# A change to a kernel

A Trainium2 kernel in Tile for eight cores. Each change is traced through the code before it is run; then its result is given, and at the end why.

## The inputs

From the reference program:

~~~python
kernel_name = 'mk_seq_postln_d1_jaxref_r8_c81600'
~~~

The reference program's inputs, by name, type and shape, before any split over the cores:

~~~text
L0_attn_x: bfloat16 [32, 256, 128]
L0_attn_Wq: bfloat16 [512, 128]
L0_attn_Wk: bfloat16 [512, 128]
L0_attn_Wv: bfloat16 [1024, 128]
L0_ffn_w1_w: bfloat16 [512, 128]
L0_ffn_w1_s: bfloat16 [512]
L0_ffn_w2_w: bfloat16 [512, 128]
L0_ffn_w2_s: bfloat16 [512]
L0_ffn_h1_w: bfloat16 [512, 512]
L0_ffn_h1_s: bfloat16 [512]
L0_ffn_h2_w: bfloat16 [512, 512]
L0_ffn_h2_s: bfloat16 [512]
L0_ffn_w3_w: bfloat16 [128, 512]
L0_ffn_w3_s: bfloat16 [128]
~~~

## The kernel

This version passes the check below.

~~~python
from concourse import bass, mybir
from concourse.libnrt import (
    PhysicalAddress,
    get_dma_mask_from_physical,
    logical_to_physical_core_id,
)
from concourse.masks import make_identity
AF = mybir.ActivationFunctionType
ALU = mybir.AluOpType
BF = mybir.dt.bfloat16
F32 = mybir.dt.float32
ET = mybir.EngineType
B, H, EPS = 4, 8, 1e-5
GROUPS = ((0, 1, 2), (3, 4, 5), (6, 7))
BANK = 2048
WARM = 18
ORDER = """
QK_0_0_0/v/0 QK_0_0_3/v/1 QK_0_1_0/s/2 QK_0_1_3/s/3 QK_0_0_1/v/4 FH_0_2/-/ V_0_1_1/v/5 S_1_0/-/6 S_0_0/-/0 V_3_0_1/v/2
QK_0_1_1/v/4 QK_0_0_2/s/3 V_0_1_0/s/5 QK_0_1_2/v/2 V_0_0_0/v/6 QK_1_0_1/v/7 V_1_1_1/s/4 S_0_1/-/0 S_0_2/-/2
QK_1_1_1/v/5 V_0_0_1/s/6 QK_1_1_2/v/4 V_1_1_0/v/7 PP_0_0/-/0 S_0_3/-/4 S_1_2/-/2 PP_0_1/-/6 V_1_0_1/s/0 PP_0_2/-/4
PS_0_0/-/ PS_0_1/-/ PS_0_2/-/ V_2_0_1/s/1 S_1_3/-/2 S_1_1/-/6 V_1_0_0/v/0 V_2_0_0/v/1 QK_1_0_2/v/4 V_3_1_0/s/5
PP_1_2/-/2 PS_0_3/-/ QK_1_1_0/s/0 QK_1_0_0/v/1 S_3_1/-/6 FH_0_1/-/ PP_1_1/-/4 S_2_2/-/2 S_2_1/-/6 V_2_1_0/s/0 LNA_0/-/
PS_1_1/-/ V_3_1_1/v/1 PP_1_0/-/4 PS_1_0/-/ LNB_0/-/ V_2_1_1/s/2 S_2_0/-/6 S_3_0/-/0 PS_1_2/-/ QK_1_0_3/v/3 PP_2_1/-/4
X1T_0/s/2 PS_1_3/-/ PP_2_0/-/6 L0_0_1/-/3,2 V_3_0_0/s/0 QK_1_1_3/s/1 FH_0_0/-/ S_3_2/-/4 LNA_1/-/ FH_0_3/-/ PS_2_0/-/
PP_3_0/-/6 S_3_3/-/0 PP_3_1/-/2 LNB_1/-/ L0_0_0/-/4,5 S_2_3/-/0 FH_1_3/-/ PP_3_2/-/6 HS_3_0/-/2 X1T_1/s/3 PP_2_2/-/0
HS_2_0/-/4 L0_1_1/-/3,5 FH_1_2/-/ HS_3_1/-/ L0_1_0/-/6,7 PS_2_1/-/ HS_3_2/-/ H1_0_1/-/0 FH_1_0/-/ FH_1_1/-/ LNA_3/-/
FLAG/-/ H1_0_0/-/3 HS_2_1/-/ LNA_2/-/ LNB_3/-/ H1_1_0/-/5 FLAGPE/-/3 FLAGV/-/ LNB_2/-/ H1_1_1/-/1 X1T_3/v/5 IF/-/
H2_0_0/-/6 X1T_2/v/7 L0_3_1/-/0,1 H2_0_1/-/2 L0_2_0/-/3,4 L0_2_1/-/5,0 L0_3_0/-/7,2 H2_1_1/-/1 FW3/-/ L3_0/-/3
H2_1_0/-/6 H1_2_1/-/4 L3_1/-/5 LNC_0/-/ H1_2_0/-/2 H1_3_1/-/4 H2_2_1/-/1 H1_3_0/-/2 LNC_1/-/ H2_2_0/-/4 LND_0/-/
H2J_0_1/-/0 H2J_0_0/-/1 L3_2/-/7 H2J_1_1/-/4 H2J_1_0/-/6 L3J_0/-/3 L3J_1/-/4 LND_1/-/ GA_0/-/ LNC_2/-/ LNCJ_0/-/
LNCJ_1/-/ LND_2/-/ GA_1/-/ LNDJ_0/-/ GA_2/-/ LNDJ_1/-/ GA_3/-/
"""
HEADSUM = (4, 4, 1, 0)
def input_shard_spec():
    return {"L0_attn_x": (("core_a", "core_b", "hbm"), None, None)}
def kernel(tc, ins, outs):
    nc = tc.nc
    out = outs[0]
    x = ins["L0_attn_x"]
    with (
        tc.sbuf_pool(name="const", bufs=1) as cp,
        tc.sbuf_pool(name="work", bufs=2) as wp,
        tc.sbuf_pool(name="pt", bufs=6) as pp,
        tc.psum_pool(name="psum", bufs=1) as ps,
    ):
        uid = [0]
        def bank(b, shape, dt=F32):
            uid[0] += 1
            return ps.tile(shape, dt, name=f"ps{uid[0]}", tag=f"ps{uid[0]}", offset=b * BANK)
        xT = cp.tile([128, B, 256], BF, name="xT")
        xn = cp.tile([128, B, 2, 128], BF, name="xn")
        wqn = cp.tile([128, 4, 128], BF, name="wqn")
        wkn = cp.tile([128, 4, 128], BF, name="wkn")
        wqT = cp.tile([128, 512], BF, name="wqT")
        wkT = cp.tile([128, 512], BF, name="wkT")
        wvT = cp.tile([128, 8, 128], BF, name="wvT")
        wr = [cp.tile([128, 512], BF, name="w1r"), cp.tile([128, 512], BF, name="w2r")]
        hr = [cp.tile([128, 4, 512], BF, name="h1r"), cp.tile([128, 4, 512], BF, name="h2r")]
        w3r = cp.tile([128, 4, 128], BF, name="w3r")
        w1T = cp.tile([128, 512], BF, name="w1T")
        w2T = cp.tile([128, 512], BF, name="w2T")
        h1T = cp.tile([128, 4, 512], BF, name="h1T")
        h2T = cp.tile([128, 4, 512], BF, name="h2T")
        w3T = cp.tile([128, 4, 128], BF, name="w3T")
        srow = [cp.tile([128, n], BF, name=f"srow{i}") for i, n in enumerate((512, 512, 512, 512, 128))]
        def dmaT(o, i):
            nc.sync.dma_start(out=o, in_=i, transpose=True)
        nc.sync.dma_start(out=wqn[:], in_=ins["L0_attn_Wq"].rearrange("(p c) d -> p c d", c=4))
        nc.scalar.dma_start(out=wkn[:], in_=ins["L0_attn_Wk"].rearrange("(p c) d -> p c d", c=4))
        dmaT(xT[:, 0:2].rearrange("d b n -> d (b n)"), x[0:2].rearrange("b n d -> (b n) d"))
        dmaT(wvT[:].rearrange("i c d -> i (c d)"), ins["L0_attn_Wv"][:, :])
        dmaT(xT[:, 2:4].rearrange("d b n -> d (b n)"), x[2:4].rearrange("b n d -> (b n) d"))
        ident = cp.tile([128, 128], BF, name="ident")
        make_identity(nc, ident[:])
        kc = cp.tile([128, 4, 2], F32, name="kc")
        nc.gpsimd.memset(kc[:, :, 0:1], EPS)
        nc.gpsimd.memset(kc[:, :, 1:2], -0.5)
        ones = cp.tile([128, 1], BF, name="ones")
        nc.gpsimd.memset(ones[:], 1.0)
        V = cp.tile([128, B, 2, 8, 129], BF, name="V")
        nc.gpsimd.memset(V[:, :, :, :, 128:129].rearrange("p b m h o -> p (b m h) o"), 1.0)
        nc.sync.dma_start(out=xn[:], in_=x.rearrange("b (p j) d -> p b j d", p=128))
        for i, n in enumerate(("w1", "w2", "h1", "h2", "w3")):
            sn = ins[f"L0_ffn_{n}_s"]
            nc.sync.dma_start(out=srow[i][:], in_=sn.rearrange("(a o) -> a o", a=1).to_broadcast([128, sn.shape[0]]))
        dmaT(wr[0][:], ins["L0_ffn_w1_w"][:, :])
        dmaT(wr[1][:], ins["L0_ffn_w2_w"][:, :])
        for i, n in enumerate(("h1", "h2")):
            dmaT(hr[i][:], ins[f"L0_ffn_{n}_w"][:, :])
        dmaT(w3r[:], ins["L0_ffn_w3_w"][:, :])
        g = nc.gpsimd
        def fold_w():
            g.tensor_tensor(out=w1T[:], in0=wr[0][:], in1=srow[0][:], op=ALU.mult)
            g.tensor_tensor(out=w2T[:], in0=wr[1][:], in1=srow[1][:], op=ALU.mult)
        def fold_h(i, ic):
            g.tensor_tensor(out=(h1T, h2T)[i][:, ic, :], in0=hr[i][:, ic, :], in1=srow[2 + i][:], op=ALU.mult)
        def fold_w3():
            g.tensor_tensor(out=w3T[:], in0=w3r[:], in1=srow[4][:].unsqueeze(1).to_broadcast([128, 4, 128]), op=ALU.mult)
        def evac(o, i, eng):
            if eng == "v":
                nc.vector.tensor_copy(out=o, in_=i)
            else:
                nc.scalar.copy(out=o, in_=i)
        QT = cp.tile([128, 4, B, 256], BF, name="QT")
        KT = cp.tile([128, 4, B, 256], BF, name="KT")
        x1 = cp.tile([128, B, 2, 128], BF, name="x1")
        x1T = cp.tile([128, B, 2, 128], BF, name="x1T")
        y = cp.tile([128, B, 2, 128], BF, name="y")
        recv = cp.tile([128, 7, B, 256], BF, name="recv")
        R = cp.tile([128, B, 2, 8, 1], F32, name="R")
        def fl(t):
            return t.rearrange("p b j d -> p (b j) d")
        def fl2(t):
            return t.rearrange("p b j d -> p (b j d)")
        def xq(half):
            return xT[:, 2 * half : 2 * half + 2, :].rearrange("d b (p j) -> d b j p", j=2)
        def xk(half):
            return xT[:, 2 * half : 2 * half + 2, :].rearrange("d b n -> d (b n)")
        def qk1(w, half, c, eng, bk):
            wT, dst = ((wqT, QT), (wkT, KT))[w]
            t = bank(bk, [128, 512])
            nc.tensor.matmul(t[:], lhsT=wT[:, 128 * c : 128 * c + 128], rhs=(xk, xq)[w == 0](half), start=True, stop=True)
            evac(dst[:, c, 2 * half : 2 * half + 2].rearrange("p b n -> p (b n)"), t[:], eng)
        def v1(b, mb, k, eng, bk):
            t = bank(bk, [128, 4, 128])
            nc.tensor.matmul(t[:].rearrange("p c d -> p (c d)"), lhsT=xT[:, b, 128 * mb : 128 * mb + 128],
                             rhs=wvT[:, 4 * k : 4 * k + 4].rearrange("p c d -> p (c d)"), start=True, stop=True)
            evac(V[:, b, mb, 4 * k : 4 * k + 4, 0:128], t[:], eng)
        def ln_stats(srcs):
            n = len(srcs)
            st = wp.tile([128, 4, 6], F32, tag="st", name="st", bufs=4)
            mv = wp.tile([128, 4, 2], F32, tag="mv", name="mv", bufs=4)
            rs = wp.tile([128, 4, 1], F32, tag="rs", name="rs", bufs=4)
            for j in range(n):
                nc.vector.bn_stats(out=st[:, j, :], in_=srcs[j])
            for j in range(n):
                nc.vector.bn_aggr(out=mv[:, j, :], in_=st[:, j, :])
            nc.gpsimd.tensor_tensor(out=rs[:, 0:n], in0=mv[:, 0:n, 1:2], in1=kc[:, 0:n, 0:1], op=ALU.add)
            nc.gpsimd.tensor_tensor(out=rs[:, 0:n], in0=rs[:, 0:n], in1=kc[:, 0:n, 1:2], op=ALU.pow)
            return mv, rs
        def ln_apply(srcs, dsts, mv, rs):
            for j in range(len(srcs)):
                nc.vector.tensor_scalar(out=dsts[j], in0=srcs[j], scalar1=mv[:, j, 0:1], scalar2=rs[:, j],
                                        op0=ALU.subtract, op1=ALU.mult)
        pts, zs, accs, lns = {}, {}, {}, {}
        def scores(b, c, bk):
            t = bank(bk, [128, 2, 2, 256])
            for mb in range(2):
                for hh in range(2):
                    sl = slice(64 * hh, 64 * hh + 64)
                    nc.tensor.matmul(t[:, hh, mb, :], lhsT=KT[sl, c, b, 128 * mb : 128 * mb + 128],
                                     rhs=QT[sl, c, b, :], start=True, stop=True)
            pt = pp.tile([128, 2, 2, 256], BF, tag="pt", name="pt")
            nc.scalar.activation(out=pt[:], in_=t[:], func=AF.Exp)
            pts[b, c] = pt
        def pv(b, gi, bk):
            g = GROUPS[gi]
            n = len(g)
            if b not in zs:
                zs[b] = wp.tile([128, 2, 8, 128], BF, tag="z", name="z", bufs=3)
            t = bank(bk, [128, 2, 512])
            for nb in range(2):
                for s, h in enumerate(g):
                    for mb in range(2):
                        nc.tensor.matmul(t[:, nb, 129 * s : 129 * s + 129],
                                         lhsT=pts[b, h // 2][:, h % 2, mb, 128 * nb : 128 * nb + 128],
                                         rhs=V[:, b, mb, h, :], start=(mb == 0), stop=(mb == 1))
            o = t[:, :, 0 : 129 * n].rearrange("p b (s d) -> p b s d", d=129)
            r = R[:, b, :, g[0] : g[0] + n]
            nc.vector.reciprocal(out=r, in_=o[:, :, :, 128:129])
            nc.vector.tensor_tensor(out=zs[b][:, :, g[0] : g[0] + n, :], in0=o[:, :, :, 0:128],
                                    in1=r.to_broadcast([128, 2, n, 128]), op=ALU.mult)
        zps = {}
        def poolsum(b, i):
            z, g = zs[b], nc.gpsimd
            if HEADSUM[b] == 1:
                if b not in zps:
                    zps[b] = wp.tile([128, 2, 4, 128], BF, tag="zp", name="zp")
                g.tensor_tensor(out=zps[b][:, :, 2 * i : 2 * i + 2], in0=z[:, :, 4 * i : 4 * i + 2], in1=z[:, :, 4 * i + 2 : 4 * i + 4], op=ALU.add)
                return
            if b not in zps:
                zps[b] = wp.tile([128, 2, 4, 128], F32, tag="zq", name="zq")
            q = zps[b]
            if i < 2:
                g.tensor_tensor(out=q[:, :, 2 * i : 2 * i + 2], in0=z[:, :, 4 * i : 4 * i + 2], in1=z[:, :, 4 * i + 2 : 4 * i + 4], op=ALU.add)
            elif i == 2:
                g.tensor_tensor(out=q[:, :, 0:2], in0=q[:, :, 0:2], in1=q[:, :, 2:4], op=ALU.add)
            else:
                a = wp.tile([128, 2, 128], F32, tag="acc", name="acc")
                g.tensor_tensor(out=a[:], in0=q[:, :, 0, :], in1=q[:, :, 1, :], op=ALU.add)
                g.tensor_tensor(out=a[:], in0=a[:], in1=xn[:, b], op=ALU.add)
                accs[b] = a
        def headsum(b, gi, bk=None):
            if gi == 0:
                accs[b] = bank(bk, [128, 2, 128])
                nc.tensor.matmul(accs[b][:], lhsT=ident[:], rhs=xn[:, b], start=True, stop=False)
            if HEADSUM[b] == 1:
                parts, end = [zps[b][:, :, k, :] for k in (2 * gi, 2 * gi + 1)], gi == 1
            else:
                parts, end = [zs[b][:, :, h, :] for h in GROUPS[gi]], gi == 2
            for k, z in enumerate(parts):
                nc.tensor.matmul(accs[b][:], lhsT=ident[:], rhs=z, start=False, stop=(end and k == len(parts) - 1))
        def acc(b):
            return [accs[b][:, j, :] for j in range(2)]
        def ln1_a(b):
            lns[b] = ln_stats(acc(b))
        def ln1_b(b):
            ln_apply(acc(b), [x1[:, b, j, :] for j in range(2)], *lns[b])
        g0 = [wp.tile([128, 4, 512], BF, tag="g0", name=f"g0{i}") for i in range(2)]
        g1 = [wp.tile([128, 4, 512], BF, tag="g1", name=f"g1{i}") for i in range(2)]
        g2 = [wp.tile([128, 4, 512], BF, tag="g2", name=f"g2{i}") for i in range(2)]
        def x1t(b, eng, bk):
            t = bank(bk, [128, 2, 128], BF)
            for j in range(2):
                nc.tensor.transpose(t[:, j, :], x1[:, b, j, :], ident[:])
            evac(x1T[:, b], t[:], eng)
        def l0(b, c, banks):
            rhs = x1T[:, b].rearrange("p j d -> p (j d)")
            ta = bank(banks[0], [128, 2, 256])
            tb = bank(banks[1], [128, 2, 256])
            for t, w in ((ta, w1T), (tb, w2T)):
                for k in range(2):
                    o = 128 * (2 * c + k)
                    nc.tensor.matmul(t[:, k, :], lhsT=w[:, o : o + 128], rhs=rhs, start=True, stop=True)
            th = wp.tile([128, 2, 256], F32, tag="th", name="th", bufs=3)
            nc.scalar.activation(out=th[:], in_=ta[:], func=AF.Tanh, scale=0.5)
            sl = wp.tile([128, 2, 256], F32, tag="sl", name="sl", bufs=3)
            nc.vector.scalar_tensor_tensor(out=sl[:], in0=th[:], scalar=1.0, in1=ta[:], op0=ALU.add, op1=ALU.mult)
            cols = slice(256 * (b % 2), 256 * (b % 2) + 256)
            nc.vector.tensor_tensor(out=g0[b // 2][:, 2 * c : 2 * c + 2, cols], in0=sl[:], in1=tb[:], op=ALU.mult)
        def hidden(src, dst, wT, scale, b, op, bk, lo=0, hi=256):
            cols = slice(256 * (b % 2) + lo, 256 * (b % 2) + hi)
            t = bank(bk, [128, 2, hi - lo])
            for k in range(2):
                o = 128 * (2 * op + k)
                for ic in range(4):
                    nc.tensor.matmul(t[:, k, :], lhsT=wT[:, ic, o : o + 128], rhs=src[b // 2][:, ic, cols],
                                     start=(ic == 0), stop=(ic == 3))
            nc.scalar.activation(out=dst[b // 2][:, 2 * op : 2 * op + 2, cols], in_=t[:], func=AF.Gelu, scale=scale)
        ln2 = {}
        def l3(blocks, bk):
            t = bank(bk, [128, len(blocks), 128])
            for i, (b, j) in enumerate(blocks):
                tb = 2 * (b % 2) + j
                nc.tensor.matmul(t[:, i, :], lhsT=ident[:], rhs=x1[:, b, j, :], start=True, stop=False)
                for ic in range(4):
                    nc.tensor.matmul(t[:, i, :], lhsT=g2[b // 2][:, ic, 128 * tb : 128 * tb + 128],
                                     rhs=w3T[:, ic, :], start=False, stop=(ic == 3))
            srcs = [t[:, i, :] for i in range(len(blocks))]
            ln2[blocks[0]] = [srcs, blocks]
        def ln2_a(key):
            ln2[key].append(ln_stats(ln2[key][0]))
        def ln2_b(key):
            srcs, blocks, mr = ln2[key]
            ln_apply(srcs, [y[:, b, j, :] for b, j in blocks], *mr)
            if key != (3, 0):
                store(key[0])
        def store(b):
            nc.sync.dma_start(out=out[b].rearrange("(p j) d -> p (j d)", p=128),
                              in_=y[:, b].rearrange("p j d -> p (j d)"))
        fi = cp.tile([1, 1], mybir.dt.int32, name="fi")
        f3 = cp.tile([128, 1], BF, name="f3")
        fps = []
        def flag_rows():
            Rf = R[:].rearrange("p a b c o -> p (a b c o)")
            f1 = wp.tile([128, 64], F32, tag="f1", name="f1")
            f2 = wp.tile([128, 64], F32, tag="f2", name="f2")
            nc.vector.tensor_scalar(out=f1[:], in0=Rf, scalar1=1e-24, scalar2=None, op0=ALU.is_ge)
            nc.vector.scalar_tensor_tensor(out=f2[:], in0=Rf, scalar=1e24, in1=f1[:], op0=ALU.is_le, op1=ALU.mult)
            nc.vector.tensor_reduce(out=f3[:], in_=f2[:], axis=mybir.AxisListType.X, op=ALU.min)
        def flag_count(bk):
            fps.append(bank(bk, [1, 1]))
            nc.tensor.matmul(fps[0][:], lhsT=f3[:], rhs=ones[:], start=True, stop=True)
        def flag_value():
            nc.vector.tensor_scalar(out=fi[:], in0=fps[0][:], scalar1=127.5, scalar2=None, op0=ALU.is_lt)
        def exact_attention(b, c, z):
            qs = wp.tile([128, 256], BF, tag="qs", name="qs")
            ks = wp.tile([128, 256], BF, tag="ks", name="ks")
            nc.vector.tensor_copy(out=qs[:], in_=QT[:, bass.ds(c, 1), bass.ds(b, 1), :].rearrange("p c b n -> p (c b n)"))
            nc.vector.tensor_copy(out=ks[:], in_=KT[:, bass.ds(c, 1), bass.ds(b, 1), :].rearrange("p c b n -> p (c b n)"))
            for hh in range(2):
                sl, h = slice(64 * hh, 64 * hh + 64), bass.ds(2 * c + hh, 1)
                for nb in range(2):
                    t = bank(0, [128, 256])
                    nc.tensor.matmul(t[:], lhsT=qs[sl, 128 * nb : 128 * nb + 128], rhs=ks[sl, :], start=True, stop=True)
                    nm = wp.tile([128, 1], F32, tag="nm", name="nm")
                    nc.vector.tensor_reduce(out=nm[:], in_=t[:], axis=mybir.AxisListType.X, op=ALU.max)
                    nc.vector.tensor_scalar(out=nm[:], in0=nm[:], scalar1=-1.0, scalar2=None, op0=ALU.mult)
                    pn = wp.tile([128, 256], BF, tag="pn", name="pn")
                    nc.scalar.activation(out=pn[:], in_=t[:], func=AF.Exp, bias=nm[:, 0:1])
                    tt = bank(1, [128, 2, 128], BF)
                    for mb in range(2):
                        nc.tensor.transpose(tt[:, mb, :], pn[:, 128 * mb : 128 * mb + 128], ident[:])
                    pm = wp.tile([128, 2, 128], BF, tag="pm", name="pm")
                    nc.vector.tensor_copy(out=pm[:], in_=tt[:])
                    o = bank(2, [128, 129])
                    for mb in range(2):
                        nc.tensor.matmul(o[:], lhsT=pm[:, mb, :], rhs=V[:, bass.ds(b, 1), mb, h, :].rearrange("p b h d -> p (b h d)"),
                                         start=(mb == 0), stop=(mb == 1))
                    r = wp.tile([128, 1], F32, tag="rr", name="rr")
                    nc.vector.reciprocal(out=r[:], in_=o[:, 128:129])
                    nc.vector.tensor_scalar(out=z[:, nb, h, :].rearrange("p h d -> p (h d)"), in0=o[:, 0:128], scalar1=r[:, 0:1], scalar2=None, op0=ALU.mult)
        def exact_x1():
            with tc.For_i(0, B, 1) as b:
                z = wp.tile([128, 2, 8, 128], BF, tag="z", name="z", bufs=3)
                with tc.For_i(0, 4, 1) as c:
                    exact_attention(b, c, z)
                a = bank(3, [128, 2, 128])
                nc.tensor.matmul(a[:], lhsT=ident[:], rhs=xn[:, bass.ds(b, 1)].rearrange("p b j d -> p (b j) d"), start=True, stop=False)
                for h in range(H):
                    nc.tensor.matmul(a[:], lhsT=ident[:], rhs=z[:, :, h, :], start=False, stop=(h == H - 1))
                srcs = [a[:, j, :] for j in range(2)]
                ln_apply(srcs, [x1[:, bass.ds(b, 1), j, :].rearrange("p b d -> p (b d)") for j in range(2)], *ln_stats(srcs))
        outv = out.rearrange("(r b) (p j) d -> b p r (j d)", b=B, p=128)
        chunks = ([(0, 2, 0, 256)], [(2, 3, 0, 256)], [(3, 4, 0, 128), (3, 4, 128, 256)])
        def gather(cc, i):
            k, n = ((0, 0), (1, 0), (2, 0), (2, 1))[i]
            b0, b1, c0, c1 = chunks[k][n]
            for arm in tc.SwitchCoreId([ET.Pool, ET.SP]):
                me = arm.logical % 8
                base = arm.logical - me
                p0 = logical_to_physical_core_id(base, arm.node_id_4, trn_type="TRN2")
                if me == 0:
                    if n < len(chunks[k]) - 1:
                        continue
                    if k == 0:
                        cc.wait_entry_barrier(synchronizes=[recv[:]])
                    tot = 0
                    for r in range(1, 8):
                        src = logical_to_physical_core_id(base + r, arm.node_id_4, trn_type="TRN2")
                        tot += len(chunks[k]) * bin(get_dma_mask_from_physical(src, p0)).count("1")
                    cc.wait_inc(cc.sems[k], tot, acquire=[recv[:, :, b, :] for b in range(b0, b1)])
                    for b in range(b0, b1):
                        nc.sync.dma_start(out=outv[b][:, 1:8, :], in_=recv[:, :, b, :])
                else:
                    pa0 = PhysicalAddress.from_phys(p0, node_id=arm.node_id_4)
                    m = get_dma_mask_from_physical(arm.pa.phys, p0)
                    ysrc = y[:].rearrange("p b j d -> p b (j d)")
                    cc.remote_dma(recv[:, me - 1, b0:b1, c0:c1], ysrc[:, b0:b1, c0:c1],
                                  remote_sem=cc.sems[k], pid=pa0.pnc, routing_id=pa0.rid, dma_engine_mask=m)
        with tc.manual_schedule(engines={ET.PE, ET.Activation, ET.DVE, ET.Pool, ET.SP}):
            warm = bank(7, [128, 128])
            for _ in range(WARM):
                nc.tensor.matmul(warm[:], lhsT=ident[:], rhs=ident[:], start=True, stop=True)
            fold_w()
            def wtrans(src, dst, bk):
                t = bank(bk, [128, 8, 128], BF)
                for c in range(4):
                    nc.tensor.transpose(t[:, c, :], src[:, c, :], ident[:])
                d = dst[:].rearrange("d (p c) -> d c p", c=4)
                evac(d[:, :, 0:64], t[:, 0:4, 0:64], "s")
                evac(d[:, :, 64:128], t[:, 0:4, 64:128], "v")
            wtrans(wqn, wqT, 6)
            wtrans(wkn, wkT, 7)
            pieces = {
                "QK": lambda a, e, k: qk1(a[1], a[0], a[2], e, k[0]),
                "V": lambda a, e, k: v1(a[0], a[1], a[2], e, k[0]),
                "S": lambda a, e, k: scores(a[0], a[1], k[0]),
                "PP": lambda a, e, k: pv(a[0], a[1], k[0]),
                "PS": lambda a, e, k: poolsum(a[0], a[1]),
                "HS": lambda a, e, k: headsum(a[0], a[1], *k),
                "LNA": lambda a, e, k: ln1_a(a[0]),
                "LNB": lambda a, e, k: ln1_b(a[0]),
                "FH": lambda a, e, k: fold_h(a[0], a[1]),
                "FW3": lambda a, e, k: fold_w3(),
                "X1T": lambda a, e, k: x1t(a[0], e, k[0]),
                "L0": lambda a, e, k: l0(a[0], a[1], k),
                "H1": lambda a, e, k: hidden(g0, g1, h1T, 0.5, a[0], a[1], k[0]),
                "H2": lambda a, e, k: hidden(g1, g2, h2T, 1.0, a[0], a[1], k[0]),
                "H2J": lambda a, e, k: hidden(g1, g2, h2T, 1.0, 3, a[1], k[0], 128 * a[0], 128 * a[0] + 128),
                "L3": lambda a, e, k: l3([(a[0], 0), (a[0], 1)], k[0]),
                "L3J": lambda a, e, k: l3([(3, a[0])], k[0]),
                "LNC": lambda a, e, k: ln2_a((a[0], 0)),
                "LND": lambda a, e, k: ln2_b((a[0], 0)),
                "LNCJ": lambda a, e, k: ln2_a((3, a[0])),
                "LNDJ": lambda a, e, k: ln2_b((3, a[0])),
                "GA": lambda a, e, k: gather(cc, a[0]),
                "FLAG": lambda a, e, k: flag_rows(),
                "FLAGPE": lambda a, e, k: flag_count(k[0]),
                "FLAGV": lambda a, e, k: flag_value(),
            }
            order = [item.split("/") for item in ORDER.split()]
            order = [(n.split("_")[0], [int(v) for v in n.split("_")[1:]], e, [int(v) for v in k.split(",") if v]) for n, e, k in order]
            cut = [n for n, *_ in order].index("IF")
            for n, a, e, k in order[:cut]:
                pieces[n](a, e, k)
            flag = nc.values_load(fi[0:1, 0:1], min_val=0, max_val=1)
            with tc.collective(replica_groups=[list(range(8))], shared_outs=[recv[:]], sems=len(chunks)) as cc:
                with tc.If(flag > 0, preferred_fallthrough_block=False):
                    exact_x1()
                    for n, a, e, k in order[:cut]:
                        if n in ("X1T", "L0", "H1"):
                            pieces[n](a, e, k)
                for n, a, e, k in order[cut + 1 :]:
                    pieces[n](a, e, k)
~~~

## The check

Each version is built for the chip and then run in the instruction-level simulator with its race detector on. The run must end, and the outputs must be finite and agree with the reference within bounds. A version can fail by a data race, a semaphore race, a deadlock, NaN or inf, wrong values, a read of memory that it has not written, or a refusal by the build. The simulator fills memory that was never written with NaN and refuses most reads of bytes that still belong to an earlier tile. Tile gives a tile its slot at its first write; tiles of one tag take their slots in the order in which the code first writes them, while other ready work may be reordered; a deadlock over slots is found when the kernel is built.

## Change 1, to the kernel above

~~~diff
--- before.py
+++ after.py
@@ -15,20 +15,20 @@
 BANK = 2048
 WARM = 18
 ORDER = """
-QK_0_0_0/v/0 QK_0_0_3/v/1 QK_0_1_0/s/2 QK_0_1_3/s/3 QK_0_0_1/v/4 FH_0_2/-/ V_0_1_1/v/5 S_1_0/-/6 S_0_0/-/0 V_3_0_1/v/2
-QK_0_1_1/v/4 QK_0_0_2/s/3 V_0_1_0/s/5 QK_0_1_2/v/2 V_0_0_0/v/6 QK_1_0_1/v/7 V_1_1_1/s/4 S_0_1/-/0 S_0_2/-/2
-QK_1_1_1/v/5 V_0_0_1/s/6 QK_1_1_2/v/4 V_1_1_0/v/7 PP_0_0/-/0 S_0_3/-/4 S_1_2/-/2 PP_0_1/-/6 V_1_0_1/s/0 PP_0_2/-/4
-PS_0_0/-/ PS_0_1/-/ PS_0_2/-/ V_2_0_1/s/1 S_1_3/-/2 S_1_1/-/6 V_1_0_0/v/0 V_2_0_0/v/1 QK_1_0_2/v/4 V_3_1_0/s/5
-PP_1_2/-/2 PS_0_3/-/ QK_1_1_0/s/0 QK_1_0_0/v/1 S_3_1/-/6 FH_0_1/-/ PP_1_1/-/4 S_2_2/-/2 S_2_1/-/6 V_2_1_0/s/0 LNA_0/-/
-PS_1_1/-/ V_3_1_1/v/1 PP_1_0/-/4 PS_1_0/-/ LNB_0/-/ V_2_1_1/s/2 S_2_0/-/6 S_3_0/-/0 PS_1_2/-/ QK_1_0_3/v/3 PP_2_1/-/4
-X1T_0/s/2 PS_1_3/-/ PP_2_0/-/6 L0_0_1/-/3,2 V_3_0_0/s/0 QK_1_1_3/s/1 FH_0_0/-/ S_3_2/-/4 LNA_1/-/ FH_0_3/-/ PS_2_0/-/
-PP_3_0/-/6 S_3_3/-/0 PP_3_1/-/2 LNB_1/-/ L0_0_0/-/4,5 S_2_3/-/0 FH_1_3/-/ PP_3_2/-/6 HS_3_0/-/2 X1T_1/s/3 PP_2_2/-/0
-HS_2_0/-/4 L0_1_1/-/3,5 FH_1_2/-/ HS_3_1/-/ L0_1_0/-/6,7 PS_2_1/-/ HS_3_2/-/ H1_0_1/-/0 FH_1_0/-/ FH_1_1/-/ LNA_3/-/
-FLAG/-/ H1_0_0/-/3 HS_2_1/-/ LNA_2/-/ LNB_3/-/ H1_1_0/-/5 FLAGPE/-/3 FLAGV/-/ LNB_2/-/ H1_1_1/-/1 X1T_3/v/5 IF/-/
-H2_0_0/-/6 X1T_2/v/7 L0_3_1/-/0,1 H2_0_1/-/2 L0_2_0/-/3,4 L0_2_1/-/5,0 L0_3_0/-/7,2 H2_1_1/-/1 FW3/-/ L3_0/-/3
-H2_1_0/-/6 H1_2_1/-/4 L3_1/-/5 LNC_0/-/ H1_2_0/-/2 H1_3_1/-/4 H2_2_1/-/1 H1_3_0/-/2 LNC_1/-/ H2_2_0/-/4 LND_0/-/
-H2J_0_1/-/0 H2J_0_0/-/1 L3_2/-/7 H2J_1_1/-/4 H2J_1_0/-/6 L3J_0/-/3 L3J_1/-/4 LND_1/-/ GA_0/-/ LNC_2/-/ LNCJ_0/-/
-LNCJ_1/-/ LND_2/-/ GA_1/-/ LNDJ_0/-/ GA_2/-/ LNDJ_1/-/ GA_3/-/
+QK_0_0_0/v/0 QK_0_0_1/s/1 QK_0_1_0/s/2 QK_0_1_1/v/3 QK_0_0_2/s/4 QK_0_1_3/s/5 QK_0_1_2/s/6 V_2_1_0/v/7 V_0_0_0/v/0
+S_0_0/-/2 S_1_1/-/4 V_0_1_1/v/1 QK_0_0_3/v/7 V_0_0_1/s/6 QK_1_1_0/v/0 V_0_1_0/v/1 S_0_1/-/2 S_0_2/-/4 V_1_0_1/v/7
+QK_1_0_0/v/6 V_1_1_1/s/0 QK_1_1_2/v/1 PP_0_0/-/2 S_0_3/-/4 S_1_0/-/6 PP_0_1/-/0 S_1_3/-/4 PP_0_2/-/2 V_1_0_0/s/6
+QK_1_1_1/s/7 FH_0_2/-/ FW_0/-/ QK_1_0_3/v/0 V_1_1_0/v/1 FH_1_1/-/ S_3_0/-/4 S_1_2/-/2 S_2_0/-/6 QK_1_0_1/v/0 FH_1_2/-/
+V_2_1_1/v/1 PS_0_0/-/ PP_1_0/-/4 PS_0_1/-/ PS_0_2/-/ PS_0_3/-/ QK_1_0_2/s/0 FW_1/-/ PP_1_2/-/2 LNA_0/-/ V_2_0_0/s/1
+QK_1_1_3/s/6 V_2_0_1/v/7 S_2_1/-/4 PP_1_1/-/0 S_2_2/-/2 FH_0_3/-/ PS_1_0/-/ LNB_0/-/ S_2_3/-/4 PP_2_0/-/6 V_3_0_0/s/0
+PS_1_1/-/ PP_2_1/-/2 X1T_0/s/1 V_3_1_0/s/4 PS_1_2/-/ PP_2_2/-/6 L0_0_0/-/5,0 V_3_1_1/s/1 PS_1_3/-/ L0_0_1/-/4,2
+PS_2_0/-/ LNA_1/-/ S_3_1/-/6 PS_2_1/-/ FH_0_1/-/ V_3_0_1/s/3 S_3_2/-/0 S_3_3/-/6 PP_3_0/-/4 LNB_1/-/ PP_3_1/-/2
+FH_0_0/-/ HS_2_0/-/0 PP_3_2/-/6 X1T_1/s/1 FH_1_3/-/ FH_1_0/-/ HS_3_0/-/4 HS_2_1/-/ L0_1_0/-/5,1 HS_3_1/-/ HS_3_2/-/
+L0_1_1/-/2,3 LNA_3/-/ LNA_2/-/ H1_0_0/-/6 FLAG/-/ H1_0_1/-/5 H1_1_1/-/1 H1_1_0/-/7 LNB_3/-/ FLAGPE/-/5 FLAGV/-/
+LNB_2/-/ X1T_3/v/1 IF/-/ H2_1_0/-/2 X1T_2/v/3 H2_0_1/-/6 FW3/-/ L0_2_0/-/7,4 L0_2_1/-/5,0 L0_3_1/-/1,6 L0_3_0/-/3,2
+H2_1_1/-/7 H2_0_0/-/4 H1_2_0/-/5 L3_0/-/7 H1_2_1/-/6 L3_1/-/0 H1_3_0/-/1 H2_2_0/-/6 H2_2_1/-/4 H1_3_1/-/1 L3_2/-/6
+H2J_0_1/-/3 LNC_0/-/ LNC_1/-/ H2J_1_1/-/7 LNC_2/-/ LND_0/-/ LND_1/-/ GA_0/-/ H2J_0_0/-/6 LND_2/-/ H2J_1_0/-/5
+L3J_0/-/4 GA_1/-/ LNCJ_0/-/ L3J_1/-/2 LNCJ_1/-/ LNDJ_0/-/ GA_2/-/ LNDJ_1/-/ GA_3/-/
 """
 HEADSUM = (4, 4, 1, 0)
 def input_shard_spec():
@@ -65,11 +65,27 @@
         srow = [cp.tile([128, n], BF, name=f"srow{i}") for i, n in enumerate((512, 512, 512, 512, 128))]
         def dmaT(o, i):
             nc.sync.dma_start(out=o, in_=i, transpose=True)
+        def dma_srow(eng, i):
+            sn = ins[f"L0_ffn_{('w1', 'w2', 'h1', 'h2', 'w3')[i]}_s"]
+            eng.dma_start(out=srow[i][:], in_=sn.rearrange("(a o) -> a o", a=1).to_broadcast([128, sn.shape[0]]))
         nc.sync.dma_start(out=wqn[:], in_=ins["L0_attn_Wq"].rearrange("(p c) d -> p c d", c=4))
         nc.scalar.dma_start(out=wkn[:], in_=ins["L0_attn_Wk"].rearrange("(p c) d -> p c d", c=4))
         dmaT(xT[:, 0:2].rearrange("d b n -> d (b n)"), x[0:2].rearrange("b n d -> (b n) d"))
+        dma_srow(nc.scalar, 2)
         dmaT(wvT[:].rearrange("i c d -> i (c d)"), ins["L0_attn_Wv"][:, :])
+        dma_srow(nc.scalar, 3)
         dmaT(xT[:, 2:4].rearrange("d b n -> d (b n)"), x[2:4].rearrange("b n d -> (b n) d"))
+        nc.scalar.dma_start(out=xn[:, 0:3], in_=x[0:3].rearrange("b (p j) d -> p b j d", p=128))
+        dmaT(hr[0][:], ins["L0_ffn_h1_w"][:, :])
+        dmaT(hr[1][:], ins["L0_ffn_h2_w"][:, :])
+        dmaT(wr[0][:], ins["L0_ffn_w1_w"][:, :])
+        dma_srow(nc.sync, 0)
+        dmaT(wr[1][:], ins["L0_ffn_w2_w"][:, :])
+        dma_srow(nc.sync, 1)
+        dmaT(w3r[:], ins["L0_ffn_w3_w"][:, :])
+        dma_srow(nc.sync, 4)
+        for r in range(2):
+            nc.sync.dma_start(out=xn[64 * r : 64 * r + 64, 3], in_=x[3].rearrange("(j q r) d -> r q j d", j=2, r=2)[r])
         ident = cp.tile([128, 128], BF, name="ident")
         make_identity(nc, ident[:])
         kc = cp.tile([128, 4, 2], F32, name="kc")
@@ -79,19 +95,9 @@
         nc.gpsimd.memset(ones[:], 1.0)
         V = cp.tile([128, B, 2, 8, 129], BF, name="V")
         nc.gpsimd.memset(V[:, :, :, :, 128:129].rearrange("p b m h o -> p (b m h) o"), 1.0)
-        nc.sync.dma_start(out=xn[:], in_=x.rearrange("b (p j) d -> p b j d", p=128))
-        for i, n in enumerate(("w1", "w2", "h1", "h2", "w3")):
-            sn = ins[f"L0_ffn_{n}_s"]
-            nc.sync.dma_start(out=srow[i][:], in_=sn.rearrange("(a o) -> a o", a=1).to_broadcast([128, sn.shape[0]]))
-        dmaT(wr[0][:], ins["L0_ffn_w1_w"][:, :])
-        dmaT(wr[1][:], ins["L0_ffn_w2_w"][:, :])
-        for i, n in enumerate(("h1", "h2")):
-            dmaT(hr[i][:], ins[f"L0_ffn_{n}_w"][:, :])
-        dmaT(w3r[:], ins["L0_ffn_w3_w"][:, :])
         g = nc.gpsimd
-        def fold_w():
-            g.tensor_tensor(out=w1T[:], in0=wr[0][:], in1=srow[0][:], op=ALU.mult)
-            g.tensor_tensor(out=w2T[:], in0=wr[1][:], in1=srow[1][:], op=ALU.mult)
+        def fold_w(i):
+            g.tensor_tensor(out=(w1T, w2T)[i][:], in0=wr[i][:], in1=srow[i][:], op=ALU.mult)
         def fold_h(i, ic):
             g.tensor_tensor(out=(h1T, h2T)[i][:, ic, :], in0=hr[i][:, ic, :], in1=srow[2 + i][:], op=ALU.mult)
         def fold_w3():
@@ -106,27 +112,35 @@
         x1 = cp.tile([128, B, 2, 128], BF, name="x1")
         x1T = cp.tile([128, B, 2, 128], BF, name="x1T")
         y = cp.tile([128, B, 2, 128], BF, name="y")
-        recv = cp.tile([128, 7, B, 256], BF, name="recv")
+        recv = [cp.tile([128, 7, n, 256], BF, name=f"recv{n}") for n in (2, 1)]
+        recv += [cp.tile([64, 7, 2, 128], BF, name=f"recvj{j}") for j in range(2)]
         R = cp.tile([128, B, 2, 8, 1], F32, name="R")
         def fl(t):
             return t.rearrange("p b j d -> p (b j) d")
         def fl2(t):
             return t.rearrange("p b j d -> p (b j d)")
-        def xq(half):
-            return xT[:, 2 * half : 2 * half + 2, :].rearrange("d b (p j) -> d b j p", j=2)
+        def xq(b):
+            if b < 3:
+                return xT[:, b, :].rearrange("d (p j) -> d j p", j=2)
+            return xT[:, b, :].rearrange("d (j q r) -> d j r q", j=2, r=2)
         def xk(half):
             return xT[:, 2 * half : 2 * half + 2, :].rearrange("d b n -> d (b n)")
         def qk1(w, half, c, eng, bk):
             wT, dst = ((wqT, QT), (wkT, KT))[w]
             t = bank(bk, [128, 512])
-            nc.tensor.matmul(t[:], lhsT=wT[:, 128 * c : 128 * c + 128], rhs=(xk, xq)[w == 0](half), start=True, stop=True)
+            lhsT = wT[:, 128 * c : 128 * c + 128]
+            if w == 1:
+                nc.tensor.matmul(t[:], lhsT=lhsT, rhs=xk(half), start=True, stop=True)
+            else:
+                for i in range(2):
+                    nc.tensor.matmul(t[:, 256 * i : 256 * i + 256], lhsT=lhsT, rhs=xq(2 * half + i), start=True, stop=True)
             evac(dst[:, c, 2 * half : 2 * half + 2].rearrange("p b n -> p (b n)"), t[:], eng)
         def v1(b, mb, k, eng, bk):
             t = bank(bk, [128, 4, 128])
             nc.tensor.matmul(t[:].rearrange("p c d -> p (c d)"), lhsT=xT[:, b, 128 * mb : 128 * mb + 128],
                              rhs=wvT[:, 4 * k : 4 * k + 4].rearrange("p c d -> p (c d)"), start=True, stop=True)
             evac(V[:, b, mb, 4 * k : 4 * k + 4, 0:128], t[:], eng)
-        def ln_stats(srcs):
+        def ln_stats(srcs, eps_dve=False):
             n = len(srcs)
             st = wp.tile([128, 4, 6], F32, tag="st", name="st", bufs=4)
             mv = wp.tile([128, 4, 2], F32, tag="mv", name="mv", bufs=4)
@@ -135,7 +149,10 @@
                 nc.vector.bn_stats(out=st[:, j, :], in_=srcs[j])
             for j in range(n):
                 nc.vector.bn_aggr(out=mv[:, j, :], in_=st[:, j, :])
-            nc.gpsimd.tensor_tensor(out=rs[:, 0:n], in0=mv[:, 0:n, 1:2], in1=kc[:, 0:n, 0:1], op=ALU.add)
+            if eps_dve:
+                nc.vector.tensor_scalar(out=rs[:, 0:n], in0=mv[:, 0:n, 1:2], scalar1=EPS, scalar2=None, op0=ALU.add)
+            else:
+                nc.gpsimd.tensor_tensor(out=rs[:, 0:n], in0=mv[:, 0:n, 1:2], in1=kc[:, 0:n, 0:1], op=ALU.add)
             nc.gpsimd.tensor_tensor(out=rs[:, 0:n], in0=rs[:, 0:n], in1=kc[:, 0:n, 1:2], op=ALU.pow)
             return mv, rs
         def ln_apply(srcs, dsts, mv, rs):
@@ -239,25 +256,34 @@
             nc.scalar.activation(out=dst[b // 2][:, 2 * op : 2 * op + 2, cols], in_=t[:], func=AF.Gelu, scale=scale)
         ln2 = {}
         def l3(blocks, bk):
-            t = bank(bk, [128, len(blocks), 128])
+            n = len(blocks)
+            t = bank(bk, [128, n, 128])
             for i, (b, j) in enumerate(blocks):
                 tb = 2 * (b % 2) + j
-                nc.tensor.matmul(t[:, i, :], lhsT=ident[:], rhs=x1[:, b, j, :], start=True, stop=False)
+                if n == 1:
+                    nc.tensor.matmul(t[:, i, :], lhsT=ident[:], rhs=x1[:, b, j, :], start=True, stop=False)
                 for ic in range(4):
                     nc.tensor.matmul(t[:, i, :], lhsT=g2[b // 2][:, ic, 128 * tb : 128 * tb + 128],
-                                     rhs=w3T[:, ic, :], start=False, stop=(ic == 3))
+                                     rhs=w3T[:, ic, :], start=(ic == 0 and n > 1), stop=(ic == 3))
+            ln2[blocks[0]] = [t, blocks]
+        def ln2_a(key):
+            t, blocks = ln2[key]
+            if len(blocks) > 1:
+                r = wp.tile([128, 2, 128], F32, tag="r2", name="r2")
+                nc.vector.tensor_tensor(out=r[:], in0=t[:], in1=x1[:, key[0]], op=ALU.add)
+                t = r
             srcs = [t[:, i, :] for i in range(len(blocks))]
-            ln2[blocks[0]] = [srcs, blocks]
-        def ln2_a(key):
-            ln2[key].append(ln_stats(ln2[key][0]))
+            ln2[key] = [srcs, blocks, ln_stats(srcs, eps_dve=True)]
         def ln2_b(key):
             srcs, blocks, mr = ln2[key]
             ln_apply(srcs, [y[:, b, j, :] for b, j in blocks], *mr)
-            if key != (3, 0):
-                store(key[0])
-        def store(b):
-            nc.sync.dma_start(out=out[b].rearrange("(p j) d -> p (j d)", p=128),
-                              in_=y[:, b].rearrange("p j d -> p (j d)"))
+            if key[0] < 3:
+                nc.sync.dma_start(out=out[key[0]].rearrange("(p j) d -> p (j d)", p=128),
+                                  in_=y[:, key[0]].rearrange("p j d -> p (j d)"))
+            else:
+                o = out[3].rearrange("(j q r) d -> j r q d", j=2, r=2)[key[1]]
+                for r in range(2):
+                    nc.sync.dma_start(out=o[r], in_=y[64 * r : 64 * r + 64, 3, key[1], :])
         fi = cp.tile([1, 1], mybir.dt.int32, name="fi")
         f3 = cp.tile([128, 1], BF, name="f3")
         fps = []
@@ -311,38 +337,46 @@
                     nc.tensor.matmul(a[:], lhsT=ident[:], rhs=z[:, :, h, :], start=False, stop=(h == H - 1))
                 srcs = [a[:, j, :] for j in range(2)]
                 ln_apply(srcs, [x1[:, bass.ds(b, 1), j, :].rearrange("p b d -> p (b d)") for j in range(2)], *ln_stats(srcs))
+        ysrc = y[:].rearrange("p b j d -> p b (j d)")
         outv = out.rearrange("(r b) (p j) d -> b p r (j d)", b=B, p=128)
-        chunks = ([(0, 2, 0, 256)], [(2, 3, 0, 256)], [(3, 4, 0, 128), (3, 4, 128, 256)])
+        outj = out.rearrange("(r b) (j q t) d -> b j q r (t d)", b=B, j=2, t=2)
+        def chunk_sends(i, slot):
+            if i == 0:
+                return [(recv[0][:, slot], ysrc[:, 0:2])]
+            if i == 1:
+                return [(recv[1][:, slot, 0], ysrc[:, 2])]
+            return [(recv[i][:, slot, r], y[64 * r : 64 * r + 64, 3, i - 2, :]) for r in range(2)]
+        def chunk_store(i):
+            if i == 0:
+                for b in range(2):
+                    nc.sync.dma_start(out=outv[b][:, 1:8, :], in_=recv[0][:, :, b, :])
+            elif i == 1:
+                nc.sync.dma_start(out=outv[2][:, 1:8, :], in_=recv[1][:, :, 0, :])
+            else:
+                nc.sync.dma_start(out=outj[3][i - 2][:, 1:8, :], in_=recv[i][:].rearrange("q s r d -> q s (r d)"))
         def gather(cc, i):
-            k, n = ((0, 0), (1, 0), (2, 0), (2, 1))[i]
-            b0, b1, c0, c1 = chunks[k][n]
             for arm in tc.SwitchCoreId([ET.Pool, ET.SP]):
                 me = arm.logical % 8
                 base = arm.logical - me
                 p0 = logical_to_physical_core_id(base, arm.node_id_4, trn_type="TRN2")
                 if me == 0:
-                    if n < len(chunks[k]) - 1:
-                        continue
-                    if k == 0:
-                        cc.wait_entry_barrier(synchronizes=[recv[:]])
+                    if i == 0:
+                        cc.wait_entry_barrier(synchronizes=[t[:] for t in recv])
                     tot = 0
                     for r in range(1, 8):
                         src = logical_to_physical_core_id(base + r, arm.node_id_4, trn_type="TRN2")
-                        tot += len(chunks[k]) * bin(get_dma_mask_from_physical(src, p0)).count("1")
-                    cc.wait_inc(cc.sems[k], tot, acquire=[recv[:, :, b, :] for b in range(b0, b1)])
-                    for b in range(b0, b1):
-                        nc.sync.dma_start(out=outv[b][:, 1:8, :], in_=recv[:, :, b, :])
+                        tot += len(chunk_sends(i, 0)) * bin(get_dma_mask_from_physical(src, p0)).count("1")
+                    cc.wait_inc(cc.sems[i], tot, acquire=[recv[i][:]])
+                    chunk_store(i)
                 else:
                     pa0 = PhysicalAddress.from_phys(p0, node_id=arm.node_id_4)
                     m = get_dma_mask_from_physical(arm.pa.phys, p0)
-                    ysrc = y[:].rearrange("p b j d -> p b (j d)")
-                    cc.remote_dma(recv[:, me - 1, b0:b1, c0:c1], ysrc[:, b0:b1, c0:c1],
-                                  remote_sem=cc.sems[k], pid=pa0.pnc, routing_id=pa0.rid, dma_engine_mask=m)
+                    for dst, src in chunk_sends(i, me - 1):
+                        cc.remote_dma(dst, src, remote_sem=cc.sems[i], pid=pa0.pnc, routing_id=pa0.rid, dma_engine_mask=m)
         with tc.manual_schedule(engines={ET.PE, ET.Activation, ET.DVE, ET.Pool, ET.SP}):
             warm = bank(7, [128, 128])
             for _ in range(WARM):
                 nc.tensor.matmul(warm[:], lhsT=ident[:], rhs=ident[:], start=True, stop=True)
-            fold_w()
             def wtrans(src, dst, bk):
                 t = bank(bk, [128, 8, 128], BF)
                 for c in range(4):
@@ -362,6 +396,7 @@
                 "LNA": lambda a, e, k: ln1_a(a[0]),
                 "LNB": lambda a, e, k: ln1_b(a[0]),
                 "FH": lambda a, e, k: fold_h(a[0], a[1]),
+                "FW": lambda a, e, k: fold_w(a[0]),
                 "FW3": lambda a, e, k: fold_w3(),
                 "X1T": lambda a, e, k: x1t(a[0], e, k[0]),
                 "L0": lambda a, e, k: l0(a[0], a[1], k),
@@ -385,7 +420,7 @@
             for n, a, e, k in order[:cut]:
                 pieces[n](a, e, k)
             flag = nc.values_load(fi[0:1, 0:1], min_val=0, max_val=1)
-            with tc.collective(replica_groups=[list(range(8))], shared_outs=[recv[:]], sems=len(chunks)) as cc:
+            with tc.collective(replica_groups=[list(range(8))], shared_outs=[t[:] for t in recv], sems=4) as cc:
                 with tc.If(flag > 0, preferred_fallthrough_block=False):
                     exact_x1()
                     for n, a, e, k in order[:cut]:
~~~

### Trace

1. The hunks, in order.
 - `ORDER`: new piece sequence and bank numbers; adds `FW_0`, `FW_1`.
 - Loads: `dma_srow`; `xn` filled by `xn[:, 0:3]` plus two 64-partition loads for batch 3; FFN weight loads moved up.
 - `fold_w(i)` replaces `fold_w()`.
 - `recv` becomes four tiles: `[128,7,2,256]`, `[128,7,1,256]`, two of `[64,7,2,128]`.
 - `xq(b)` is per batch; `qk1` issues two 256-column matmuls for Q.
 - `ln_stats` gains `eps_dve`.
 - `l3` drops the identity matmul for two-block calls; `ln2_a` adds `x1` into a new work tile, tag `r2`. `ln2_b` has new stores for batch 3.
 - `gather`: four semaphores, `chunk_sends`, `chunk_store`.
 - The early `fold_w()` call goes, an `FW` entry arrives, and `tc.collective` takes `sems=4` and a list.

2. Batch 3 layout. Is one token order used everywhere? The load `"(j q r) d -> r q j d"` puts token 128j+2q+r at partition 64r+q, slot j. `xq(3)` gives `"d j r q"`, so Q column 128j+64r+q is token 128j+2q+r. In `pv`, columns 128·nb onward become partitions, so nb=j and partition 64r+q match `xn`. Example: j=1, q=5, r=1 is token 139, column 197, partition 69 in slot 1. K and V stay in natural order, and a softmax sum does not depend on that order. The local store `"(j q r) d -> j r q d"` with `y[64 * r : 64 * r + 64, 3, key[1], :]` inverts it. Consistent.

3. Receive side. `recv[i][q, slot, r, :]` gets `y[64r+q, 3, i-2, :]`. `outj[3][i-2][:, 1:8, :]` is `[64, 7, 256]` over (t d), token 128j+2q+t; the view `"q s r d -> q s (r d)"` is `[64, 7, 256]`. Sources 1..7 land in slots 0..6, through `me - 1`. Shapes and rows agree. No DMA access pattern steps partitions in a later dimension.

4. Semaphore totals. i=0 and i=1: one send per source. i=2 and i=3: two sends on `cc.sems[i]`, and `tot` has the factor `len(chunk_sends(i, 0))` = 2. The wait asks for the sum from all seven sources, so no partial fill can satisfy it. How `remote_dma` spreads 64 partitions over the mask is not printed; the count formula follows the mask as before. The entry barrier covers all four `recv` tiles at i=0, the first gather issued.

5. Q matmul halves. Do two `start=True` matmuls in one bank hurt each other? The Trainium skill's PSUM page states that such a matmul clears written-bits and not data over the bank. Each half is a complete one-matmul group over disjoint columns, so nothing accumulates afterwards. The data stay.

6. `l3` with n=2: for i=0, ic=0 starts and ic=1..3 accumulate; only then does i=1 start. Group 0 is finished before the second clear. With n=1, the identity matmul starts and all four ic use `start=False`. Both are right. The residual is added by `nc.vector.tensor_tensor(out=r[:], in0=t[:], in1=x1[:, key[0]]...)`: one PSUM input, one SBUF input, fp32 output of shape `[128,2,128]`. Legal. The VectorE `EPS` add takes an immediate and is legal too.

7. Producers in the new `ORDER`, with `QK_half_w_c`. S_0_0 follows QK_0_0_0 and QK_0_1_0; S_1_1 follows QK_0_0_1 and QK_0_1_1; S_0_3 follows QK_0_0_3 and QK_0_1_3; S_3_0 follows QK_1_0_0 and QK_1_1_0; S_2_3 follows QK_1_0_3 and QK_1_1_3. PP_0_0 has V_0_0_0 and V_0_1_0; PP_3_1 has V_3_1_1 and V_3_0_1. FW_0 and FW_1 precede L0_0_0; FH_0_0..3 precede H1_0_0; FH_1_0..3 precede H2_1_0. PS_1_0 follows PP_1_0 and PP_1_1. All present.

8. Tag `pt`, six slots. S_0_0, S_1_1, S_0_1, S_0_2: 4 live. PP_0_0 frees (0,0): 3. S_0_3, S_1_0: 5. PP_0_1: 3. S_1_3: 4. PP_0_2: 3. S_3_0, S_1_2, S_2_0: 6, exactly full. PP_1_0 frees (1,0): 5. PP_1_2: 4. S_2_1: 5. PP_1_1: 3. S_2_2, S_2_3: 5. The three PP_2 pieces leave 1; S_3_1..S_3_3 make 4. It never exceeds six. Tag `z`, three slots: the tile for b=3 is first written at PP_3_0, after PS_0_1 has finished with b=0. Closed.

9. Long-lived banks. HS_2_0 holds bank 0 until LNB_2 and HS_3_0 holds bank 4 until LNB_3. Between them appear 1, 5, 2, 3, 6, 7, never 0 or 4. L3_0 holds bank 7 until LNC_0, and H2J_1_1 takes 7 after it. L3_2 holds 6 until LNC_2, and H2J_0_0 takes 6 after it. L3J_0 on 4 and L3J_1 on 2 are not reused.

10. Tag `r2`. `r = wp.tile([128, 2, 128], F32, tag="r2", name="r2")` gives no `bufs`, and `wp` is `tc.sbuf_pool(name="work", bufs=2)`: two slots. How long does each tile live? `srcs = [t[:, i, :] ...]` with `t = r` is kept in `ln2[key]`, and `ln2_b` reads it in `ln_apply(srcs, ...)`. So each tile lives from its LNC to its LND.

11. By hand on `LNC_0/-/ LNC_1/-/ H2J_1_1/-/7 LNC_2/-/ LND_0/-/ LND_1/-/`. LNC_0 writes `r2` slot 0. LNC_1 writes slot 1. LNC_2 needs a third tile; slot 0 is released only after the two `tensor_scalar` reads of LND_0, slot 1 only after those of LND_1. Both LNDs come after LNC_2.

12. Could LND_0 be moved ahead of LNC_2? Both run on `nc.vector`, and the whole sequence is inside `tc.manual_schedule(engines={ET.PE, ET.Activation, ET.DVE, ET.Pool, ET.SP})`, which names DVE. The written order is therefore taken as the DVE order. The first instruction of LNC_2 waits for LND_0, queued behind it on the same engine. VectorE's queue is strict FIFO according to the Trainium skill's TensorE page, so hardware would not reorder it either. The cycle stands.

13. The neighbouring tags. `st`, `mv` and `rs` have `bufs=4`; LNC_0..2 hold three, and LNCJ_0 comes after LND_0..2. No block there. Only `r2` is short: three live, two slots. `LNCJ` has one block per key and takes no `r2` tile.

14. Space: `recv` goes from 14336 to 7168+3584+3584+3584 = 17920 bytes, and `r2` adds 2048. Constants of about 93 KiB and about 75 KiB of work and `pt` tiles stay well below 208 KiB.

15. Weighing. Layout, counts, banks and producers hold. The one fault is certain on the written schedule: LNC_2 needs an `r2` slot that only later VectorE work can free. A slot cycle is found when the kernel is built, before any value is computed. The remaining doubt is whether manual scheduling lets LND_0 pass LNC_2. The forecast is a deadlock over the slots of `r2`.

Verdict before the run: it deadlocks (chance of passing: 5 in 100).

### Result

The version deadlocked.

~~~text
concourse.bass_interp.DeadlockException: Deadlock detected!
Tile r2_1240 (needed by I-1241, InstTensorTensor from kernel.py::273) is waiting for a slot of tag 'r2' (without tag= or offset=, a tile's tag is its name) of pool 'work' (bufs=2); all of that tag's slots are held by r2_1208, r2_1219.
Tile ps134_1962 (needed by I-1963, InstMatmult from kernel.py::254) is waiting for a slot of tag 'ps134' (without tag= or offset=, a tile's tag is its name) of pool 'psum' (bufs=1); live tiles on the bytes of that tag's free slots: ps131_1189.
If the tiles on a line above must be live at the same time, raise bufs= for their tag or give some of them another tag.
If tiles on the same bytes must be live at the same time, give one of them other bytes, for example with offset= or a larger ring window.
Core 0, ins I-1245, InstBNStats from kernel.py::149 deadlocked waiting for instruction I-1241, InstTensorTensor from kernel.py::273 to complete in instruction I-1245
Core 0, ins I-1246, InstBNStats from kernel.py::149 deadlocked waiting for instruction I-1241, InstTensorTensor from kernel.py::273 to complete in instruction I-1246
Core 0, ins I-1246, InstBNStats from kernel.py::149 deadlocked waiting for instruction I-1245, InstBNStats from kernel.py::149 to start in instruction I-1246
Core 0, ins I-1247, InstBNStatsAggregate from kernel.py::151 deadlocked waiting for instruction I-1245, InstBNStats from kernel.py::149 to complete in instruction I-1247
Core 0, ins I-1247, InstBNStatsAggregate from kernel.py::151 deadlocked waiting for instruction I-1246, InstBNStats from kernel.py::149 to start in instruction I-1247
Core 0, ins I-1248, InstBNStatsAggregate from kernel.py::151 deadlocked waiting for instruction I-1247, InstBNStatsAggregate from kernel.py::151 to start in instruction I-1248
Core 0, ins I-1249, InstTensorScalarPtr from kernel.py::153 deadlocked waiting for instruction I-1247, InstBNStatsAggregate from kernel.py::151 to complete in instruction I-1249
[cut]
~~~

## Trying a fix

Steps 10 to 12 found it: `r2_1240` is the tile of `LNC_2`, and the holders `r2_1208` and `r2_1219` belong to `LNC_0` and `LNC_1`. `ps134_1962` only follows: `H2J_0_0` wants bank 6 from `L3_2`. A third `r2` slot keeps the new order; the message is cut.

~~~diff
--- before.py
+++ after.py
@@ -270,5 +270,5 @@
             t, blocks = ln2[key]
             if len(blocks) > 1:
-                r = wp.tile([128, 2, 128], F32, tag="r2", name="r2")
+                r = wp.tile([128, 2, 128], F32, tag="r2", name="r2", bufs=3)
                 nc.vector.tensor_tensor(out=r[:], in0=t[:], in1=x1[:, key[0]], op=ALU.add)
                 t = r
~~~

Only three calls of `ln2_a` have two blocks, so three slots serve every `r2` tile without reuse. `LNC_2` can then read bank 6 and release it to `H2J_0_0`. The third slot costs 1024 bytes per partition, little beside the space left. What remains is a fault that the deadlock hid, most likely in the 64-partition remote sends and their counts; the printed shapes and totals agree, so passing is likely. Chance of passing: 88 in 100.

The patched version passed the check.

The run confirms the cause: one more slot ended the deadlock, and the remote sends that the forecast doubted passed with their counts, though the patched version was not run on a chip. The patch cures the fault and keeps the change whole; the price is 1024 bytes per partition. Another place to mend is `ORDER`: `LND_0` before `LNC_2` would free a slot, an order that no run tested.

## Why change 1 failed

Tile gives a tile its slot at its first write and frees the slot after the last use. A write that finds no free slot waits. It waits for ever where the reads that would free a slot stand behind it: here those of `LND_0` and `LND_1` follow `LNC_2` in the DVE order, so three slots are needed. Before the change no `r2` tile existed: `l3` added `x1` by an identity matmul and LayerNorm read the PSUM tile directly, in a bank that `ORDER` chose for each piece.

On a chip. The build stops while the instructions are being ordered, so no program exists and nothing reaches a chip.

The trace in hindsight. The forecast of the trace was right. Step 11 decided it, with the lifetimes from step 10.

Step 14 is false in "about 75 KiB of work and `pt` tiles": the larger tiles alone add to 82944 bytes, 81 KiB; the total still fits below 208 KiB. Step 13 is false for `st` in "LNC_0..2 hold three": `bn_aggr` reads each `st` tile last, inside its own LNC, so none is held to LND; three holds for `mv` and `rs`.

Step 15 left open how the builder treats the written DVE order; the result settles that LND_0 did not pass LNC_2. Step 9 named the bank 6 pair without seeing that it would block too. The failed build did not test steps 2 to 7; the patched version, otherwise the same, passed in the simulator.

To carry over. When a change puts a work tile between two pieces of a hand-ordered schedule, walk the order and count how many tiles of its tag are live at once, from first write to last reader. Compare that count with the tile's `bufs`, or with the pool's default when the tile gives none. A count above it deadlocks where the reader that would free a slot waits, on its own engine or through others, for the write that needs the slot; otherwise that write only waits.
